# A change to a kernel

A Trainium2 kernel in Tile for eight cores. Each change is traced through the code before it is run; then its result is given, and at the end why.

## The inputs

From the reference program:

~~~python
kernel_name = 'mk_decoder_preln_d1_seqx_r8_404d3a'
~~~

The reference program's inputs, by name, type and shape, before any split over the cores:

~~~text
x: bfloat16 [4, 256, 256]
ctx_2048: bfloat16 [4, 256, 256]
L0_attn_w_qkv: bfloat16 [768, 256]
L0_attn_w_o: bfloat16 [256, 256]
L0_ffn_w1: bfloat16 [1024, 256]
L0_ffn_b1: bfloat16 [1024]
L0_ffn_w2: bfloat16 [256, 1024]
L0_ffn_b2: bfloat16 [256]
~~~

## The kernel

This version passes the check below. Parts that the changes do not touch are left out, as marked.

~~~python
import numpy as np
import ml_dtypes
from concourse import mybir
import concourse.bass as bass
from concourse.libnrt import PhysicalAddress, get_dma_mask_from_physical, logical_to_physical_core_id
A = mybir.AluOpType
F = mybir.ActivationFunctionType
X = mybir.AxisListType.X
f32 = mybir.dt.float32
bf = mybir.dt.bfloat16
i32 = mybir.dt.int32
ET = mybir.EngineType
MAGIC = 12582912.0
NEG = -1.0e9
SC32 = float(1.0 / np.sqrt(np.float32(32.0)))
RLO, RHI = 1.0e-20, 1.0e25
SAFE_BITS = int(np.float32(128 * 24).view(np.int32))
def input_shard_spec():
    return {
        "x": (("core_a", "core_b"), None, None),
        "ctx_2048": (("core_a", "core_b"), None, None),
    }
def kernel(tc, ins, outs):
    nc = tc.nc
    V, S, T, G, SP = nc.vector, nc.scalar, nc.tensor, nc.gpsimd, nc.sync
# ... lines 26 to 35 left out
    for s in range(2):
        for u in range(2):
            c0 = 128 + 256 * u + 128 * s
            cn_np[:, :, c0:c0 + 128] = np.tile(mb_np[:, 64 * u + 32 * s:64 * u + 32 * s + 32, 128 * u:128 * u + 128], (1, 4, 1))
# ... lines 40 to 51 left out
    with (
        tc.tile_pool(name="c", bufs=1) as cp,
        tc.tile_pool(name="w", bufs=2) as wp,
        tc.tile_pool(name="pb", bufs=1, space=bass.MemoryType.PSUM) as pb,
        tc.tile_pool(name="pt", bufs=2, space=bass.MemoryType.PSUM) as pt,
    ):
        def bank(tag, name):
            return pb.tile([128, 512], f32, tag=tag, name=name)
        def tbank(tag, name):
            return pb.tile([128, 8, 128], bf, tag=tag, name=name)
        cpv = lambda d, s: V.tensor_copy(d, s)
        cps = lambda d, s: S.activation(d, s, F.Copy)
        sgn = lambda d, s: S.activation(d, s, F.Sign)
        every = cp.tile([128, 8, 256], bf, name="every")
        mine = cp.tile([128, 256], bf, name="mine")
        with tc.manual_schedule():
            nhalf = cp.tile([128, 2], f32, name="nhalf")
            V.memset(nhalf[:, 0:1], -0.5)
            V.memset(nhalf[:, 1:2], 0.5)
            warm = cp.tile([128, 512], bf, name="warm")
            V.memset(warm[:], 0.0)
            epsb = cp.tile([128, 1], f32, name="epsb")
            V.memset(epsb[:], 1e-5)
            dum = cp.tile([128, 1], f32, name="dum")
            ident_t = cp.tile([128, 128], bf, name="ident_t")
# ... lines 77 to 79 left out
            xa = cp.tile([128, 2, 256], bf, name="xa")
            SP.dma_start(out=xa[:], in_=x[0, :, :].rearrange("(t p) d -> p t d", p=128))
            wq = cp.tile([128, 6, 256], bf, name="wq")
# ... lines 83 to 88 left out
            cst = cp.tile([128, 672], bf, name="cst")
            SP.dma_start(out=cst[:], in_=cn_d[bass.ds(hid, 1), :, :].rearrange("o p k -> (o p) k"))
            xo = cp.tile([128, 256], bf, name="xo")
            cx = cp.tile([128, 256], bf, name="cx")
            def own_rows(q, idx, t, s):
                q.dma_start(out=t[0:64, :], in_=s[0, bass.ds(idx * 64, 64), :])
                q.dma_start(out=t[64:128, :], in_=s[0, bass.ds(192 - idx * 64, 64), :])
            own_rows(SP, hid, cx, ctx)
            own_rows(SP, hid, xo, x)
            wot = cp.tile([128, 2, 256], bf, name="wot")
            SP.dma_start(out=wot[:], in_=wo[:, :].rearrange("(t p) d -> p t d", p=128))
            w1t = cp.tile([128, 8, 256], bf, name="w1t")
            SP.dma_start(out=w1t[:], in_=w1[:, :].rearrange("(t p) d -> p t d", p=128))
            w2t = cp.tile([128, 2, 1024], bf, name="w2t")
            SP.dma_start(out=w2t[:], in_=w2[:, :].rearrange("(t p) d -> p t d", p=128))
            cen_t = cp.tile([128, 2, 259], bf, name="cen_t")
            SP.dma_start(out=cen_t[:], in_=ce_d[:, :, :])
            b1r = cp.tile([128, 1024], bf, name="b1r")
            b2b = cp.tile([128, 256], bf, name="b2b")
            maskb = cp.tile([128, 256], f32, name="maskb")
            wqTz = cp.tile([128, 2, 2, 2, 128], bf, name="wqTz")
            V.memset(wqTz[:], 0.0)
            oneb = cp.tile([128, 1], bf, name="oneb")
            V.memset(oneb[:], 1.0)
            Vs = cp.tile([128, 2, 16, 17], bf, name="Vs")
            V.memset(Vs[:, :, :, 16:17], 1.0)
            cxT = cp.tile([128, 2, 4, 33], bf, name="cxT")
            V.memset(cxT[:, :, :, 32:33], 1.0)
            z = cp.tile([128, 259], bf, name="z")
            zlo = cp.tile([128, 259], bf, name="zlo")
# ... lines 119 to 121 left out
            hh = cp.tile([128, 1029], f32, name="hh")
            V.memset(hh[:, 0:1], float(np.sqrt(1024e-6)))
            V.memset(hh[:, 1028:1029], float(1e-5 * 32 * 1e-3))
            E2 = cp.tile([128, 16, 128], bf, name="E2")
            G.memset(E2[:, :, 0:64], 0.0)
            oneM = cp.tile([128, 128], bf, name="oneM")
            G.memset(oneM[:], 1.0)
            hl = cp.tile([128, 128], bf, name="hl")
# ... lines 130 to 133 left out
            SP.dma_start(out=maskb[:], in_=mask_d[bass.ds(hid, 1), :, :].rearrange("o p k -> (o p) k"))
            def dummy(n, d):
                for i in range(n):
                    T.matmul(d[:], warm[:, 0:128], warm[:], start=True, stop=True)
            dummy(6, bank("s0", "dm"))
            st1 = cp.tile([128, 2, 6], f32, name="st1")
            mv1 = cp.tile([128, 2, 2], f32, name="mv1")
            rr = cp.tile([128, 2], f32, name="rr1")
            def rstd(dst, var):
                lv = wp.tile([128, 2], f32, tag="lv", name="lv")
                n = dst.shape[1]
                S.activation(lv[:, 0:n], var, F.Ln, bias=epsb[:])
                S.activation(dst, lv[:, 0:n], F.Exp, scale=-0.5)
            V.bn_stats(st1[:, 0, :], xa[:, 0, :])
            V.bn_stats(st1[:, 1, :], xa[:, 1, :])
            V.bn_aggr(mv1[:, 0, :], st1[:, 0, :])
            V.bn_aggr(mv1[:, 1, :], st1[:, 1, :])
            xm = cp.tile([128, 2, 256], bf, name="xm")
            for t in range(2):
                V.tensor_scalar(xm[:, t, :], xa[:, t, :], mv1[:, t, 0:1], None, A.subtract)
            rstd(rr[:], mv1[:, :, 1])
            wqT = cp.tile([128, 2, 4, 128], bf, name="wqT")
            def wtr(p, e0):
                for i in range(2):
                    for dt in range(2):
                        T.transpose(p[:, 2 * dt + i, :], wq[:, e0 + i, 128 * dt:128 * dt + 128], ident)
            pqw = tbank("po", "pqw")
            pkw = pt.tile([128, 8, 128], bf, tag="pt", name="pkw")
            pxn = tbank("mm", "pxn")
            wtr(pqw, 0)
            p4 = pqw[:, 0:4, :].rearrange("p (d e) (a b c) -> p d (e a) b c", d=2, b=2, c=16)
            for par in range(2):
                cps(wqTz[:, :, par, :, :].rearrange("p d e (a b c) -> p d (e a) b c", b=2, c=16)[:, :, :, par, :],
# ... lines 167 to 169 left out
            xn = cp.tile([128, 2, 256], bf, name="xn")
            for t in range(2):
                V.tensor_scalar(xn[:, t, :], xm[:, t, :], rr[:, t:t + 1], None, A.mult)
            for t in range(2):
                for dt in range(2):
                    T.transpose(pxn[:, 2 * dt + t, :], xn[:, t, 128 * dt:128 * dt + 128], ident)
            xnT = cp.tile([128, 2, 256], bf, name="xnT")
            xnTo = cp.tile([128, 2, 128], bf, name="xnTo")
            V.tensor_copy(xnT[:].rearrange("p a b -> p (a b)"), pxn[:, 0:4, :].rearrange("p a b -> p (a b)"))
            p4 = pxn[:, 0:4, :].rearrange("p (a t) c -> p a (t c)", t=2)
            V.tensor_copy(xnTo[:, :, 0:64], p4[:, :, bass.ds(hv * 64, 64)])
            V.tensor_copy(xnTo[:, :, 64:128], p4[:, :, bass.ds(192 - hv * 64, 64)])
            sc1 = {}
            def open1(p, n):
                sc1[p] = bank("s%d" % p, "sc1")
                T.matmul(sc1[p][:, 0:128 * n], cst[:, 0:128], ident.unsqueeze(1).broadcast_to((128, n, 128)), start=True, stop=False)
            open1(0, 2)
            open1(1, 2)
            open1(2, 4)
            KT = cp.tile([128, 2, 256], bf, name="KT")
            QTz = cp.tile([128, 2, 2, 128], bf, name="QTz")
            E1 = cp.tile([128, 16, 128], bf, name="E1")
            def kmm(et, pk):
                for dt in range(2):
                    T.matmul(pk[:, 0:256], wqT[:, dt, et, :], xnT[:, dt, :], start=dt == 0, stop=dt == 1)
                cps(KT[:, et, :], pk[:, 0:256])
            def qmm(et, pq):
                for par in range(2):
                    c0 = 128 * par
                    for dt in range(2):
                        T.matmul(pq[:, c0:c0 + 128], wqTz[:, dt, par, et, :], xnTo[:, dt, :], start=dt == 0, stop=dt == 1)
                cpv(QTz[:, et, :, :].rearrange("p a b -> p (a b)"), pq[:, 0:256])
            heads = lambda E: E[:].rearrange("k (e p a) c -> k p e a c", e=2, a=2)
            def masks(sc, p, n, c, u):
                r0 = 32 * p
                for s in range(2):
                    T.matmul(sc[:, 0:n * c].rearrange("p (h j r) -> p h j r", h=n, r=32)[:, :, s, :],
                             cst[r0:r0 + 32, 128 + 256 * u + 128 * s:256 + 256 * u + 128 * s],
                             cst[r0:r0 + 32, 640:672].unsqueeze(1).broadcast_to((32, n, 32)), start=False, stop=s == 1)
            def score1(p, ets, opened=True):
                r0 = 32 * p
                sc = sc1[p] if opened else bank("s%d" % p, "sc1b")
                for i, et in enumerate(ets):
                    T.matmul(sc[:, 256 * i:256 * i + 256], KT[r0:r0 + 32, et, 0:128],
                             QTz[r0:r0 + 32, et, :, :].rearrange("p a b -> p (a b)"), start=not opened, stop=opened and et == ets[-1])
                if not opened:
                    masks(sc, p, 2, 128, 0)
                n = len(ets)
                S.activation(heads(E1)[:, p, ets[0]:ets[0] + n, :, :].rearrange("k e a c -> k e (a c)"),
                             sc[:, 0:256 * n].rearrange("k (e c) -> k e c", e=n), F.Exp, scale=0.25)
            kmm(0, pt.tile([128, 512], f32, tag="pt", name="pk0"))
            qmm(0, pt.tile([128, 512], f32, tag="pt", name="pq0"))
            kmm(1, bank("po", "pk1"))
            qmm(1, bank("mm", "pq1"))
            open1(3, 4)
            score1(0, (0,))
            score1(1, (0,))
            pvw = pt.tile([128, 8, 128], bf, tag="pt", name="pvw")
            wtr(pvw, 4)
            cpv(wqT[:, :, 2:4, :], pvw[:, 0:4, :].rearrange("p (d e) c -> p d e c", d=2))
            score1(2, (0, 1))
            score1(3, (0, 1))
            score1(0, (1,), False)
            score1(1, (1,), False)
            pv = pt.tile([128, 512], f32, tag="pt", name="pv")
            for kt in range(2):
                for dt in range(2):
                    T.matmul(pv[:, 256 * kt:256 * kt + 256], xnT[:, dt, 128 * kt:128 * kt + 128],
                             wqT[:, dt, 2:4, :].rearrange("p a b -> p (a b)"), start=dt == 0, stop=dt == 1)
            V.tensor_copy(Vs[:, :, :, 0:16], pv[:].rearrange("p (k h d) -> p k h d", k=2, h=16))
            w1T = cp.tile([128, 2, 8, 128], bf, name="w1T")
            w2T = cp.tile([128, 8, 2, 128], bf, name="w2T")
            def w1half(dt):
                p = pt.tile([128, 8, 128], bf, tag="pt", name="pw1")
                for t in range(8):
                    T.transpose(p[:, t, :], w1t[:, t, 128 * dt:128 * dt + 128], ident)
                return lambda: sgn(w1T[:, dt, :, :], p[:])
            def w2half(hh):
                p = pt.tile([128, 8, 128], bf, tag="pt", name="pw2")
                for o in range(4):
                    for t in range(2):
                        T.transpose(p[:, 2 * o + t, :], w2t[:, t, 128 * (4 * hh + o):128 * (4 * hh + o) + 128], ident)
                return lambda: sgn(w2T[:, 4 * hh:4 * hh + 4, :, :].rearrange("p a b c -> p (a b) c"), p[:])
            wab = cp.tile([128, 2, 2048], bf, name="wab")
            wsum = cp.tile([128, 2], f32, name="wsum")
            wmean = cp.tile([128, 2], f32, name="wmean")
            wi = cp.tile([128, 2], f32, name="wi")
            def absw(i, src):
                V.tensor_scalar(wab[:, i, :].bitcast(i32), src.bitcast(i32), 0x7FFF7FFF, None, A.bitwise_and)
            def sumw(i, p, k):
                T.matmul(p[:, 0:128], oneM[:], wab[:, i, 128 * k:128 * k + 128], start=k == 0, stop=k == 15)
            absw(0, w1t[:].rearrange("p a b -> p (a b)"))
            pav = bank("mm", "pav")
            av = pav[:, 0:272].rearrange("p (h d) -> p h d", d=17)
            po = bank("po", "po")
            for p in (2, 3, 0, 1):
                r0 = 32 * p
                sc = bank("s%d" % p, "sc2")
                for et in range(2):
                    T.matmul(sc[:, 128 * et:128 * et + 128], KT[r0:r0 + 32, et, 128:256],
                             QTz[r0:r0 + 32, et, :, 64:128], start=et == 0, stop=False)
                masks(sc, p, 4, 64, 1)
                S.activation(heads(E2)[:, p, :, :, 64:128], sc[:, 0:256].rearrange("k (e a c) -> k e a c", e=2, a=2), F.Exp, scale=0.25)
                if p == 3:
                    woT = cp.tile([128, 2, 2, 128], bf, name="woT")
                    pwo = pt.tile([128, 8, 128], bf, tag="pt", name="pwo")
                    for dt in range(2):
                        for t in range(2):
                            T.transpose(pwo[:, 2 * dt + t, :], wot[:, t, 128 * dt:128 * dt + 128], ident)
                    for nb in range(2):
                        T.transpose(pwo[:, 4 + nb, :], cx[:, 128 * nb:128 * nb + 128], ident)
                    cpv(woT[:].rearrange("p a b c -> p (a b c)"), pwo[:, 0:4, :].rearrange("p a b -> p (a b)"))
                    cpv(cxT[:, :, :, 0:32], pwo[:, 4:6, :].rearrange("p n (g c) -> p n g c", g=4))
            T.matmul(po[:, 0:256], ident, xo[:], start=True, stop=False)
            for p in (2, 3, 0, 1):
                for h in (2 * p, 2 * p + 1, 2 * p + 8, 2 * p + 9):
                    T.matmul(av[:, h, :], E1[:, h, :], Vs[:, 0, h, :], start=True, stop=False)
                    T.matmul(av[:, h, :], E2[:, h, :], Vs[:, 1, h, :], start=False, stop=True)
            w1half(0)()
            rc = cp.tile([128, 24], f32, name="rc")
            V.reciprocal(rc[:, 0:16], av[:, :, 16])
            cxa = cp.tile([128, 256], bf, name="cxa")
            V.tensor_tensor(cxa[:].rearrange("p (h d) -> p h d", d=16), av[:, :, 0:16],
                            rc[:, 0:16].unsqueeze(2).broadcast_to((128, 16, 16)), A.mult)
            cxaT = cp.tile([128, 2, 128], bf, name="cxaT")
            def oproj(po, mid=lambda: None):
                p = tbank("s0", "pcx")
                for dt in range(2):
                    T.transpose(p[:, dt, :], cxa[:, 128 * dt:128 * dt + 128], ident)
                cpv(cxaT[:].rearrange("p a b -> p (a b)"), p[:, 0:2, :].rearrange("p a b -> p (a b)"))
                mid()
                for dt in range(2):
                    T.matmul(po[:, 0:256], cxaT[:, dt, :], woT[:, dt, :, :].rearrange("p a b -> p (a b)"), start=False,
                             stop=dt == 1)
            cxr = cp.tile([128, 256], bf, name="cxr")
            mvz = cp.tile([128, 2], f32, name="mvz")
            def wm(i):
                V.tensor_scalar(wmean[:, i:i + 1], wsum[:, i:i + 1], 1.0 / (1024 * 256), 1.0 / 127.0, A.mult, A.mult)
            def ln2(po, first):
                st = wp.tile([128, 6], f32, tag="st", name="st")
                r = wp.tile([128, 1], f32, tag="r", name="r")
                V.bn_stats(st[:], po[:, 0:256])
                V.bn_aggr(mvz[:], st[:])
                if first:
                    rstd(r[:], mvz[:, 1:2])
                else:
                    ve = wp.tile([128, 1], f32, tag="ve", name="ve")
                    V.tensor_scalar(ve[:], mvz[:, 1:2], 1e-5, None, A.add)
                    G.tensor_tensor(r[:], ve[:], nhalf[:, 0:1], A.pow)
                V.tensor_scalar(z[:, 2:258], po[:, 0:256], mvz[:, 0:1], None, A.subtract)
                V.tensor_scalar(cxr[:], cx[:], r[:], None, A.mult)
                if first:
                    V.tensor_reduce(wsum[:, 0:1], pws[:, 0:128], X, A.add)
                V.scalar_tensor_tensor(zlo[:, 2:258], po[:, 0:256], mvz[:, 0:1], z[:, 2:258], A.subtract, A.subtract)
                V.tensor_copy(z[:, 258:259], mvz[:, 0:1])
                V.tensor_tensor(zlo[:, 258:259], mvz[:, 0:1], z[:, 258:259], A.subtract)
                if first:
                    wm(0)
                    V.reciprocal(wi[:, 0:1], wmean[:, 0:1])
                    V.tensor_scalar(wi[:, 1:2], wi[:, 0:1], 1e5, None, A.mult)
# ... lines 330 to 337 left out
            EX = cp.tile([128, 4, 2, 256], bf, name="EX")
            prx = bank("mm", "prx")
            rx = prx[:, 0:264].rearrange("p (m g c) -> p m g c", m=2, g=4)
            xr = cp.tile([128, 2, 4, 32], bf, name="xr")
# ... lines 342 to 349 left out
            sg2a = w2half(0)
            def cen(tag):
                pc = bank(tag, "pc")
                T.matmul(pc[:, 0:259], ident, z[:], start=True, stop=False)
                T.matmul(pc[:, 0:259], ident, zlo[:], start=False, stop=False)
                return pc
            def xadd(pc):
                for mb in range(2):
                    T.matmul(pc[:, 0:259], xr[:, mb, :, :].rearrange("p g c -> p (g c)"), cen_t[:, mb, :], start=False, stop=mb == 1)
# ... lines 359 to 370 left out
            S.activation(dum[:], EX[:, 0, 1, 255:256], F.Gelu)
            V.reciprocal(rc[:, 16:24].rearrange("p (m g) -> p m g", m=2), rx[:, :, :, 32])
            for mb in range(2):
                V.tensor_tensor(xr[:, mb], rx[:, mb, :, 0:32], rc[:, 16 + 4 * mb:20 + 4 * mb].unsqueeze(2).broadcast_to((128, 4, 32)), A.mult)
            xadd(pcs[0])
            xadd(pcs[1])
            pws2 = bank("s0", "pws2")
            for k in range(16):
                sumw(1, pws2, k)
            cl = cp.tile([128, 24], f32, name="cl")
            eq = cp.tile([128, 24], bf, name="eq")
            G.tensor_scalar(cl[:], rc[:], RLO, RHI, A.max, A.min)
            rvs = []
            def ffn(pcs, first):
                pca, pcb = pcs
                am = wp.tile([128, 1], f32, tag="am", name="am")
                V.tensor_reduce(am[:], pca[:, 1:258], X, A.max, apply_absolute_value=True)
                vs = wp.tile([128, 1], f32, tag="vs", name="vs")
                sq = wp.tile([128, 258], bf, tag="sq", name="sq")
# ... lines 390 to 393 left out
                r = wp.tile([128, 1], f32, tag="qr", name="qr")
                V.reciprocal(r[:], am[:])
                sd = wp.tile([128, 1], f32, tag="sd", name="sd")
                G.tensor_tensor(sd[:], vs[:], nhalf[:, 1:2], A.pow)
                t = wp.tile([128, 256], f32, tag="qt", name="qt")
                V.tensor_scalar(t[:], pca[:, 2:258], r[:], 127.0, A.mult, A.mult)
                rw = wp.tile([128, 1], f32, tag="rw", name="rw")
                V.tensor_tensor(rw[:], r[:], wi[:, 0:1], A.mult)
                m2 = wp.tile([128, 1], f32, tag="m2", name="m2")
                V.tensor_copy(m2[:], pca[:, 258:259])
                xq = wp.tile([128, 256], bf, tag="xq", name="xq")
                V.tensor_scalar(xq[:], t[:], MAGIC, MAGIC, A.add, A.subtract)
                ia = wp.tile([128, 1], f32, tag="ia", name="ia")
                a1 = wp.tile([128, 1], f32, tag="a1", name="a1")
                V.tensor_scalar(ia[:], sd[:], rw[:], wi[:, 1:2], A.mult, A.min)
                V.tensor_scalar(hl[:, 0:1], sd[:], rw[:], wi[:, 1:2], A.mult, A.min)
                p = tbank("mm", "pxq")
                for dt in range(2):
                    T.transpose(p[:, dt, :], xq[:, 128 * dt:128 * dt + 128], ident)
                if first:
                    V.tensor_tensor(eq[:], cl[:], rc[:], A.is_equal)
                    pw = pt.tile([128, 512], f32, tag="pt", name="pw")
                    T.matmul(pw[0:1, 0:24], oneb[:], eq[:], start=True, stop=True)
                    fl0 = cp.tile([1, 24], f32, name="fl0")
                    fl = cp.tile([1, 1], f32, name="fl")
                    S.activation(fl0[:], pw[0:1, 0:24], F.Copy, accum_out=fl[:])
                xqT = wp.tile([128, 2, 128], bf, tag="xqT", name="xqT")
                cpv(xqT[:].rearrange("p a b -> p (a b)"), p[:, 0:2, :].rearrange("p a b -> p (a b)"))
                V.tensor_tensor(hl[:, 1:2], ia[:], hl[:, 0:1], A.subtract)
                V.reciprocal(a1[:], ia[:])
                hlT = wp.tile([128, 128], bf, tag="hlT", name="hlT")
                hsq = wp.tile([128, 1025], bf, tag="hsq", name="hsq")
                ssq = wp.tile([128, 2], f32, tag="ssq", name="ssq")
                phs = [bank("po", "ph0"), bank("s2", "ph1")]
                def ff1(c, dt):
                    T.matmul(phs[c][:], xqT[:, dt, :], w1T[:, dt, 4 * c:4 * c + 4, :].rearrange("p a b -> p (a b)"),
                             start=dt == 0, stop=False)
                def ffb(c):
                    T.matmul(phs[c][:], hlT[:], b1r[:, 512 * c:512 * c + 512], start=False, stop=True)
                ph2 = tbank("s3", "ph2")
# ... lines 434 to 441 left out
                xb = wp.tile([128, 256], f32, tag="xb", name="xb")
                V.scalar_tensor_tensor(xb[:], pca[:, 2:258], m2[:], b2b[:], A.add, A.add)
                if first:
                    dummy(12, bank("mm", "dm"))
                if first:
                    V.tensor_reduce(wsum[:, 1:2], pws2[:, 0:128], X, A.add)
                    wm(1)
                for c, (c0, c1) in enumerate(((1, 257), (257, 513), (513, 769), (769, 1025))):
                    p0 = (c0 - 1) % 512
                    S.activation(hh[:, c0:c1], phs[c0 // 513][:, p0:p0 + c1 - c0], F.Gelu, scale=a1[:])
                    if c < 3:
                        V.tensor_reduce(hh[:, 1025 + c:1026 + c], hh[:, c0:c1], X, A.max, apply_absolute_value=True)
                S.activation(hsq[:, 0:769], hh[:, 0:769], F.Square, accum_out=ssq[:, 0:1])
                am2 = wp.tile([128, 1], f32, tag="am2", name="am2")
                V.tensor_reduce(am2[:], hh[:, 769:1029], X, A.max, apply_absolute_value=True)
                r = wp.tile([128, 1], f32, tag="qr", name="qr")
                V.reciprocal(r[:], am2[:])
                r127 = wp.tile([128, 1], f32, tag="r127", name="r127")
                V.tensor_scalar(r127[:], r[:], 127.0, None, A.mult)
                t = wp.tile([128, 1024], f32, tag="qt2", name="qt2")
                hq = wp.tile([128, 1024], bf, tag="hq", name="hq")
                hqT = wp.tile([128, 8, 128], bf, tag="hqT", name="hqT")
                NB, NA = 384, 768
                V.tensor_scalar(t[:, 0:NB], hh[:, 1:1 + NB], r[:], 127.0, A.mult, A.mult)
                V.tensor_scalar(t[:, NB:NA], hh[:, 1 + NB:1 + NA], r[:], 127.0, A.mult, A.mult)
                S.activation(t[:, NA:1024], hh[:, 1 + NA:1025], F.Copy, scale=r127[:], bias=MAGIC)
                V.tensor_scalar(hq[:, 0:NB], t[:, 0:NB], MAGIC, MAGIC, A.add, A.subtract)
                V.tensor_scalar(hq[:, NB:NA], t[:, NB:NA], MAGIC, MAGIC, A.add, A.subtract)
                S.activation(hq[:, NA:1024], t[:, NA:1024], F.Copy, bias=-MAGIC)
                S.activation(hsq[:, 769:1025], hh[:, 769:1025], F.Square, accum_out=ssq[:, 1:2])
                ss = wp.tile([128, 1], f32, tag="ss", name="ss")
                V.tensor_tensor(ss[:], ssq[:, 0:1], ssq[:, 1:2], A.add)
                pa_ = pt.tile([128, 8, 128], bf, tag="pt", name="phqa")
                pb_ = pt.tile([128, 8, 128], bf, tag="pt", name="phqb")
                py = [bank("s3", "py0"), bank("mm", "py1")]
                ga, gb = (0, 1, 2), (6, 7, 3, 4, 5)
                cols = ((0, 176), (176, 256))
                for i, o in enumerate(ga):
                    T.transpose(pa_[:, i, :], hq[:, 128 * o:128 * o + 128], ident)
                cps(hqT[:, 0:3, :].rearrange("p a b -> p (a b)"), pa_[:, 0:3, :].rearrange("p a b -> p (a b)"))
                for i, o in enumerate(gb):
                    T.transpose(pb_[:, i, :], hq[:, 128 * o:128 * o + 128], ident)
                cpv(hqT[:, 3:8, :].rearrange("p a b -> p (a b)"), pb_[:, 0:5, :].rearrange("p a b -> p (a b)"))
                for os in (ga, gb):
                    for t, (c0, c1) in enumerate(cols):
                        for o in os:
                            T.matmul(py[t][:, 0:c1 - c0], hqT[:, (ga + gb).index(o), :],
                                     w2T[:, o, :, :].rearrange("p a b -> p (a b)")[:, c0:c1], start=o == ga[0], stop=o == gb[-1])
                g2 = wp.tile([128, 1], f32, tag="g2", name="g2")
                G.tensor_tensor(g2[:], ss[:], nhalf[:, 0:1], A.pow)
                a2 = wp.tile([128, 1], f32, tag="a2", name="a2")
                V.tensor_scalar(a2[:], am2[:], g2[:], 1e-5, A.mult, A.max)
# ... lines 494 to 500 left out
        with tc.If(rvs[0] < SAFE_BITS):
            for h in range(16):
# ... lines 503 to 506 left out
                sm = wp.tile([128, 256], f32, tag="sm", name="sm")
                V.scalar_tensor_tensor(sm[:], sc[:, 0:256], 0.25, maskb[:], A.mult, A.add)
                nm = wp.tile([128, 1], f32, tag="nm", name="nm")
                V.tensor_reduce(nm[:], sm[:], X, A.max, negate=True)
                e = wp.tile([128, 256], bf, tag="e", name="e")
                su = wp.tile([128, 1], f32, tag="su", name="su")
                S.activation(e[:], sm[:], F.Exp, bias=nm[:], accum_out=su[:])
                rc1 = wp.tile([128, 1], f32, tag="rc", name="rc1")
                V.reciprocal(rc1[:], su[:])
                eT = wp.tile([128, 2, 128], bf, tag="eT", name="eT")
                pe = pt.tile([128, 8, 128], bf, tag="pt", name="pe")
# ... lines 518 to 528 left out
            for g in range(4):
                r0 = 32 * g
                for mb in range(2):
                    sc = bank("s%d" % g, "sc")
                    T.matmul(sc[:, 0:256], z[r0:r0 + 32, 2 + 128 * mb:130 + 128 * mb], cxr[r0:r0 + 32, :], start=True, stop=True)
                    nm = wp.tile([128, 1], f32, tag="nm", name="nm")
                    V.tensor_reduce(nm[:], sc[:, 0:256], X, A.max, negate=True)
                    nms = wp.tile([128, 1], f32, tag="nms", name="nms")
                    V.tensor_scalar(nms[:], nm[:], SC32, None, A.mult)
                    e = wp.tile([128, 256], bf, tag="e", name="e")
                    su = wp.tile([128, 1], f32, tag="su", name="su")
                    S.activation(e[:], sc[:, 0:256], F.Exp, bias=nms[:], scale=SC32, accum_out=su[:])
                    rc1 = wp.tile([128, 1], f32, tag="rc", name="rc1")
                    V.reciprocal(rc1[:], su[:])
                    eT = wp.tile([128, 2, 128], bf, tag="eT", name="eT")
                    pe = pt.tile([128, 8, 128], bf, tag="pt", name="pe")
# ... lines 545 to 583 left out
~~~

## The check

Each version is built for the chip and then run in the instruction-level simulator with its race detector on. The run must end, and the outputs must be finite and agree with the reference within bounds. A version can fail by a data race, a semaphore race, a deadlock, NaN or inf, wrong values, a read of memory that it has not written, or a refusal by the build. The simulator fills memory that was never written with NaN and refuses most reads of bytes that still belong to an earlier tile. Tile gives a tile its slot at its first write; tiles of one tag take their slots in the order in which the code first writes them, while other ready work may be reordered; a deadlock over slots is found when the kernel is built.

## Change 1, to the kernel above

~~~diff
--- before.py
+++ after.py
@@ -70,8 +70,6 @@
             V.memset(nhalf[:, 1:2], 0.5)
             warm = cp.tile([128, 512], bf, name="warm")
             V.memset(warm[:], 0.0)
-            epsb = cp.tile([128, 1], f32, name="epsb")
-            V.memset(epsb[:], 1e-5)
             dum = cp.tile([128, 1], f32, name="dum")
             ident_t = cp.tile([128, 128], bf, name="ident_t")
             ident = ident_t[:]
@@ -122,8 +120,8 @@
             hh = cp.tile([128, 1029], f32, name="hh")
             V.memset(hh[:, 0:1], float(np.sqrt(1024e-6)))
             V.memset(hh[:, 1028:1029], float(1e-5 * 32 * 1e-3))
-            E2 = cp.tile([128, 16, 128], bf, name="E2")
-            G.memset(E2[:, :, 0:64], 0.0)
+            E = cp.tile([128, 49, 64], bf, name="E")
+            G.memset(E[:, 0, :], 0.0)
             oneM = cp.tile([128, 128], bf, name="oneM")
             G.memset(oneM[:], 1.0)
             hl = cp.tile([128, 128], bf, name="hl")
@@ -136,16 +134,20 @@
                 for i in range(n):
                     T.matmul(d[:], warm[:, 0:128], warm[:], start=True, stop=True)
             dummy(6, bank("s0", "dm"))
-            st1 = cp.tile([128, 2, 6], f32, name="st1")
+            st1 = cp.tile([128, 2, 9], f32, name="st1")
+            st2 = cp.tile([128, 9], f32, name="st2")
+            for t in (st1[:, 0, :], st1[:, 1, :], st2[:]):
+                V.memset(t[:, 6:8], 0.0)
+                V.memset(t[:, 8:9], 256e-5)
             mv1 = cp.tile([128, 2, 2], f32, name="mv1")
             rr = cp.tile([128, 2], f32, name="rr1")
             def rstd(dst, var):
                 lv = wp.tile([128, 2], f32, tag="lv", name="lv")
                 n = dst.shape[1]
-                S.activation(lv[:, 0:n], var, F.Ln, bias=epsb[:])
+                S.activation(lv[:, 0:n], var, F.Ln)
                 S.activation(dst, lv[:, 0:n], F.Exp, scale=-0.5)
-            V.bn_stats(st1[:, 0, :], xa[:, 0, :])
-            V.bn_stats(st1[:, 1, :], xa[:, 1, :])
+            V.bn_stats(st1[:, 0, 0:6], xa[:, 0, :])
+            V.bn_stats(st1[:, 1, 0:6], xa[:, 1, :])
             V.bn_aggr(mv1[:, 0, :], st1[:, 0, :])
             V.bn_aggr(mv1[:, 1, :], st1[:, 1, :])
             xm = cp.tile([128, 2, 256], bf, name="xm")
@@ -159,7 +161,7 @@
                         T.transpose(p[:, 2 * dt + i, :], wq[:, e0 + i, 128 * dt:128 * dt + 128], ident)
             pqw = tbank("po", "pqw")
             pkw = pt.tile([128, 8, 128], bf, tag="pt", name="pkw")
-            pxn = tbank("mm", "pxn")
+            pxs = [tbank("mm", "pxl"), tbank("s3", "pxh")]
             wtr(pqw, 0)
             p4 = pqw[:, 0:4, :].rearrange("p (d e) (a b c) -> p d (e a) b c", d=2, b=2, c=16)
             for par in range(2):
@@ -172,71 +174,85 @@
                 V.tensor_scalar(xn[:, t, :], xm[:, t, :], rr[:, t:t + 1], None, A.mult)
             for t in range(2):
                 for dt in range(2):
-                    T.transpose(pxn[:, 2 * dt + t, :], xn[:, t, 128 * dt:128 * dt + 128], ident)
+                    T.transpose(pxs[t][:, dt, :], xn[:, t, 128 * dt:128 * dt + 128], ident)
             xnT = cp.tile([128, 2, 256], bf, name="xnT")
             xnTo = cp.tile([128, 2, 128], bf, name="xnTo")
-            V.tensor_copy(xnT[:].rearrange("p a b -> p (a b)"), pxn[:, 0:4, :].rearrange("p a b -> p (a b)"))
-            p4 = pxn[:, 0:4, :].rearrange("p (a t) c -> p a (t c)", t=2)
-            V.tensor_copy(xnTo[:, :, 0:64], p4[:, :, bass.ds(hv * 64, 64)])
-            V.tensor_copy(xnTo[:, :, 64:128], p4[:, :, bass.ds(192 - hv * 64, 64)])
+            V.tensor_copy(xnTo[:, :, 0:64], pxs[0][:, 0:2, bass.ds(hv * 64, 64)])
+            V.tensor_copy(xnT[:, :, 0:128], pxs[0][:, 0:2, :])
+            V.tensor_copy(xnTo[:, :, 64:128], pxs[1][:, 0:2, bass.ds(64 - hv * 64, 64)])
+            cps(xnT[:, :, 128:256], pxs[1][:, 0:2, :])
             sc1 = {}
             def open1(p, n):
                 sc1[p] = bank("s%d" % p, "sc1")
                 T.matmul(sc1[p][:, 0:128 * n], cst[:, 0:128], ident.unsqueeze(1).broadcast_to((128, n, 128)), start=True, stop=False)
             open1(0, 2)
             open1(1, 2)
-            open1(2, 4)
             KT = cp.tile([128, 2, 256], bf, name="KT")
             QTz = cp.tile([128, 2, 2, 128], bf, name="QTz")
-            E1 = cp.tile([128, 16, 128], bf, name="E1")
-            def kmm(et, pk):
+            def kmm(et, p, k0, k1):
                 for dt in range(2):
-                    T.matmul(pk[:, 0:256], wqT[:, dt, et, :], xnT[:, dt, :], start=dt == 0, stop=dt == 1)
-                cps(KT[:, et, :], pk[:, 0:256])
+                    T.matmul(p, wqT[:, dt, et, :], xnT[:, dt, k0:k1], start=dt == 0, stop=dt == 1)
             def qmm(et, pq):
                 for par in range(2):
                     c0 = 128 * par
                     for dt in range(2):
                         T.matmul(pq[:, c0:c0 + 128], wqTz[:, dt, par, et, :], xnTo[:, dt, :], start=dt == 0, stop=dt == 1)
-                cpv(QTz[:, et, :, :].rearrange("p a b -> p (a b)"), pq[:, 0:256])
-            heads = lambda E: E[:].rearrange("k (e p a) c -> k p e a c", e=2, a=2)
-            def masks(sc, p, n, c, u):
+            def masks(sc, p, n, c, u, last=True):
                 r0 = 32 * p
                 for s in range(2):
-                    T.matmul(sc[:, 0:n * c].rearrange("p (h j r) -> p h j r", h=n, r=32)[:, :, s, :],
+                    T.matmul(sc.rearrange("p (h j r) -> p h j r", h=n, r=32)[:, :, s, :],
                              cst[r0:r0 + 32, 128 + 256 * u + 128 * s:256 + 256 * u + 128 * s],
-                             cst[r0:r0 + 32, 640:672].unsqueeze(1).broadcast_to((32, n, 32)), start=False, stop=s == 1)
-            def score1(p, ets, opened=True):
+                             cst[r0:r0 + 32, 640:672].unsqueeze(1).broadcast_to((32, n, 32)), start=False, stop=last and s == 1)
+            def slo(sc, p, et, start, stop):
                 r0 = 32 * p
-                sc = sc1[p] if opened else bank("s%d" % p, "sc1b")
-                for i, et in enumerate(ets):
-                    T.matmul(sc[:, 256 * i:256 * i + 256], KT[r0:r0 + 32, et, 0:128],
-                             QTz[r0:r0 + 32, et, :, :].rearrange("p a b -> p (a b)"), start=not opened, stop=opened and et == ets[-1])
-                if not opened:
-                    masks(sc, p, 2, 128, 0)
-                n = len(ets)
-                S.activation(heads(E1)[:, p, ets[0]:ets[0] + n, :, :].rearrange("k e a c -> k e (a c)"),
-                             sc[:, 0:256 * n].rearrange("k (e c) -> k e c", e=n), F.Exp, scale=0.25)
-            kmm(0, pt.tile([128, 512], f32, tag="pt", name="pk0"))
-            qmm(0, pt.tile([128, 512], f32, tag="pt", name="pq0"))
-            kmm(1, bank("po", "pk1"))
-            qmm(1, bank("mm", "pq1"))
-            open1(3, 4)
-            score1(0, (0,))
-            score1(1, (0,))
+                T.matmul(sc, KT[r0:r0 + 32, et, 0:128], QTz[r0:r0 + 32, et, :, :].rearrange("p a b -> p (a b)"), start=start, stop=stop)
+            def exps(p, b0, n, sc):
+                S.activation(E[:, 1 + 12 * p + b0:1 + 12 * p + b0 + n, :].rearrange("k b r -> k (b r)"), sc[:, 0:64 * n], F.Exp, scale=0.25)
+            pk0 = pt.tile([128, 512], f32, tag="pt", name="pk0")
+            kmm(0, pk0[:, 0:128], 0, 128)
+            cps(KT[:, 0, 0:128], pk0[:, 0:128])
+            pq0 = pt.tile([128, 512], f32, tag="pt", name="pq0")
+            qmm(0, pq0)
+            cps(QTz[:, 0, 0, :], pq0[:, 0:128])
+            cpv(QTz[:, 0, 1, :], pq0[:, 128:256])
+            pk1 = bank("po", "pk1")
+            kmm(1, pk1[:, 0:256], 0, 256)
+            kmm(0, pk1[:, 256:384], 128, 256)
+            cps(KT[:, 0, 128:256], pk1[:, 256:384])
+            cpv(KT[:, 1, :], pk1[:, 0:256])
+            pq1 = bank("mm", "pq1")
+            qmm(1, pq1)
+            cpv(QTz[:, 1, :, :].rearrange("p a b -> p (a b)"), pq1[:, 0:256])
+            for p in (2, 3):
+                sc1[p] = bank("s%d" % p, "sc1")
+            for p in range(4):
+                slo(sc1[p][:, 0:256], p, 0, p > 1, p < 2)
+                if p > 1:
+                    masks(sc1[p][:, 0:256], p, 2, 128, 0)
+                exps(p, 0, 4, sc1[p])
             pvw = pt.tile([128, 8, 128], bf, tag="pt", name="pvw")
             wtr(pvw, 4)
             cpv(wqT[:, :, 2:4, :], pvw[:, 0:4, :].rearrange("p (d e) c -> p d e c", d=2))
-            score1(2, (0, 1))
-            score1(3, (0, 1))
-            score1(0, (1,), False)
-            score1(1, (1,), False)
+            def second(p):
+                r0 = 32 * p
+                sc = bank("s%d" % p, "sc2")
+                slo(sc[:, 0:256], p, 1, True, False)
+                for et in range(2):
+                    T.matmul(sc[:, 256 + 128 * et:384 + 128 * et], KT[r0:r0 + 32, et, 128:256],
+                             QTz[r0:r0 + 32, et, :, 64:128], start=False, stop=False)
+                masks(sc[:, 0:256], p, 2, 128, 0, False)
+                masks(sc[:, 256:512], p, 4, 64, 1)
+                exps(p, 4, 8, sc)
+            second(0)
+            second(1)
             pv = pt.tile([128, 512], f32, tag="pt", name="pv")
             for kt in range(2):
                 for dt in range(2):
                     T.matmul(pv[:, 256 * kt:256 * kt + 256], xnT[:, dt, 128 * kt:128 * kt + 128],
                              wqT[:, dt, 2:4, :].rearrange("p a b -> p (a b)"), start=dt == 0, stop=dt == 1)
             V.tensor_copy(Vs[:, :, :, 0:16], pv[:].rearrange("p (k h d) -> p k h d", k=2, h=16))
+            second(2)
+            second(3)
             w1T = cp.tile([128, 2, 8, 128], bf, name="w1T")
             w2T = cp.tile([128, 8, 2, 128], bf, name="w2T")
             def w1half(dt):
@@ -258,39 +274,31 @@
                 V.tensor_scalar(wab[:, i, :].bitcast(i32), src.bitcast(i32), 0x7FFF7FFF, None, A.bitwise_and)
             def sumw(i, p, k):
                 T.matmul(p[:, 0:128], oneM[:], wab[:, i, 128 * k:128 * k + 128], start=k == 0, stop=k == 15)
+            woT = cp.tile([128, 2, 2, 128], bf, name="woT")
+            pwo = pt.tile([128, 8, 128], bf, tag="pt", name="pwo")
+            for dt in range(2):
+                for t in range(2):
+                    T.transpose(pwo[:, 2 * dt + t, :], wot[:, t, 128 * dt:128 * dt + 128], ident)
+            for nb in range(2):
+                T.transpose(pwo[:, 4 + nb, :], cx[:, 128 * nb:128 * nb + 128], ident)
+            cpv(woT[:].rearrange("p a b c -> p (a b c)"), pwo[:, 0:4, :].rearrange("p a b -> p (a b)"))
             absw(0, w1t[:].rearrange("p a b -> p (a b)"))
             pav = bank("mm", "pav")
             av = pav[:, 0:272].rearrange("p (h d) -> p h d", d=17)
             po = bank("po", "po")
-            for p in (2, 3, 0, 1):
-                r0 = 32 * p
-                sc = bank("s%d" % p, "sc2")
-                for et in range(2):
-                    T.matmul(sc[:, 128 * et:128 * et + 128], KT[r0:r0 + 32, et, 128:256],
-                             QTz[r0:r0 + 32, et, :, 64:128], start=et == 0, stop=False)
-                masks(sc, p, 4, 64, 1)
-                S.activation(heads(E2)[:, p, :, :, 64:128], sc[:, 0:256].rearrange("k (e a c) -> k e a c", e=2, a=2), F.Exp, scale=0.25)
-                if p == 3:
-                    woT = cp.tile([128, 2, 2, 128], bf, name="woT")
-                    pwo = pt.tile([128, 8, 128], bf, tag="pt", name="pwo")
-                    for dt in range(2):
-                        for t in range(2):
-                            T.transpose(pwo[:, 2 * dt + t, :], wot[:, t, 128 * dt:128 * dt + 128], ident)
-                    for nb in range(2):
-                        T.transpose(pwo[:, 4 + nb, :], cx[:, 128 * nb:128 * nb + 128], ident)
-                    cpv(woT[:].rearrange("p a b c -> p (a b c)"), pwo[:, 0:4, :].rearrange("p a b -> p (a b)"))
-                    cpv(cxT[:, :, :, 0:32], pwo[:, 4:6, :].rearrange("p n (g c) -> p n g c", g=4))
             T.matmul(po[:, 0:256], ident, xo[:], start=True, stop=False)
-            for p in (2, 3, 0, 1):
-                for h in (2 * p, 2 * p + 1, 2 * p + 8, 2 * p + 9):
-                    T.matmul(av[:, h, :], E1[:, h, :], Vs[:, 0, h, :], start=True, stop=False)
-                    T.matmul(av[:, h, :], E2[:, h, :], Vs[:, 1, h, :], start=False, stop=True)
+            for p in range(4):
+                for i in range(4):
+                    h, b = 8 * (i // 2) + 2 * p + i % 2, 1 + 12 * p
+                    T.matmul(av[:, h, :], E[:, b + 2 * i:b + 2 * i + 2, :], Vs[:, 0, h, :], start=True, stop=False)
+                    T.matmul(av[:, h, :], E[:, 0:b + 9 + i:b + 8 + i, :], Vs[:, 1, h, :], start=False, stop=True)
             w1half(0)()
             rc = cp.tile([128, 24], f32, name="rc")
             V.reciprocal(rc[:, 0:16], av[:, :, 16])
             cxa = cp.tile([128, 256], bf, name="cxa")
             V.tensor_tensor(cxa[:].rearrange("p (h d) -> p h d", d=16), av[:, :, 0:16],
                             rc[:, 0:16].unsqueeze(2).broadcast_to((128, 16, 16)), A.mult)
+            cpv(cxT[:, :, :, 0:32], pwo[:, 4:6, :].rearrange("p n (g c) -> p n g c", g=4))
             cxaT = cp.tile([128, 2, 128], bf, name="cxaT")
             def oproj(po, mid=lambda: None):
                 p = tbank("s0", "pcx")
@@ -306,16 +314,13 @@
             def wm(i):
                 V.tensor_scalar(wmean[:, i:i + 1], wsum[:, i:i + 1], 1.0 / (1024 * 256), 1.0 / 127.0, A.mult, A.mult)
             def ln2(po, first):
-                st = wp.tile([128, 6], f32, tag="st", name="st")
                 r = wp.tile([128, 1], f32, tag="r", name="r")
-                V.bn_stats(st[:], po[:, 0:256])
-                V.bn_aggr(mvz[:], st[:])
+                V.bn_stats(st2[:, 0:6], po[:, 0:256])
+                V.bn_aggr(mvz[:], st2[:])
                 if first:
                     rstd(r[:], mvz[:, 1:2])
                 else:
-                    ve = wp.tile([128, 1], f32, tag="ve", name="ve")
-                    V.tensor_scalar(ve[:], mvz[:, 1:2], 1e-5, None, A.add)
-                    G.tensor_tensor(r[:], ve[:], nhalf[:, 0:1], A.pow)
+                    G.tensor_tensor(r[:], mvz[:, 1:2], nhalf[:, 0:1], A.pow)
                 V.tensor_scalar(z[:, 2:258], po[:, 0:256], mvz[:, 0:1], None, A.subtract)
                 V.tensor_scalar(cxr[:], cx[:], r[:], None, A.mult)
                 if first:
@@ -370,16 +375,22 @@
             dummy(2, bank("s3", "dm"))
             S.activation(dum[:], EX[:, 0, 1, 255:256], F.Gelu)
             V.reciprocal(rc[:, 16:24].rearrange("p (m g) -> p m g", m=2), rx[:, :, :, 32])
+            cl = cp.tile([128, 24], f32, name="cl")
+            eq = cp.tile([128, 24], bf, name="eq")
+            G.tensor_scalar(cl[:], rc[:], RLO, RHI, A.max, A.min)
             for mb in range(2):
                 V.tensor_tensor(xr[:, mb], rx[:, mb, :, 0:32], rc[:, 16 + 4 * mb:20 + 4 * mb].unsqueeze(2).broadcast_to((128, 4, 32)), A.mult)
+            V.tensor_tensor(eq[:], cl[:], rc[:], A.is_equal)
             xadd(pcs[0])
             xadd(pcs[1])
+            pw = bank("s3", "pw")
+            T.matmul(pw[0:1, 0:24], oneb[:], eq[:], start=True, stop=True)
+            fl0 = cp.tile([1, 24], f32, name="fl0")
+            fl = cp.tile([1, 1], f32, name="fl")
+            S.activation(fl0[:], pw[0:1, 0:24], F.Copy, accum_out=fl[:])
             pws2 = bank("s0", "pws2")
             for k in range(16):
                 sumw(1, pws2, k)
-            cl = cp.tile([128, 24], f32, name="cl")
-            eq = cp.tile([128, 24], bf, name="eq")
-            G.tensor_scalar(cl[:], rc[:], RLO, RHI, A.max, A.min)
             rvs = []
             def ffn(pcs, first):
                 pca, pcb = pcs
@@ -407,23 +418,16 @@
                 a1 = wp.tile([128, 1], f32, tag="a1", name="a1")
                 V.tensor_scalar(ia[:], sd[:], rw[:], wi[:, 1:2], A.mult, A.min)
                 V.tensor_scalar(hl[:, 0:1], sd[:], rw[:], wi[:, 1:2], A.mult, A.min)
+                V.tensor_tensor(hl[:, 1:2], ia[:], hl[:, 0:1], A.subtract)
                 p = tbank("mm", "pxq")
                 for dt in range(2):
                     T.transpose(p[:, dt, :], xq[:, 128 * dt:128 * dt + 128], ident)
-                if first:
-                    V.tensor_tensor(eq[:], cl[:], rc[:], A.is_equal)
-                    pw = pt.tile([128, 512], f32, tag="pt", name="pw")
-                    T.matmul(pw[0:1, 0:24], oneb[:], eq[:], start=True, stop=True)
-                    fl0 = cp.tile([1, 24], f32, name="fl0")
-                    fl = cp.tile([1, 1], f32, name="fl")
-                    S.activation(fl0[:], pw[0:1, 0:24], F.Copy, accum_out=fl[:])
                 xqT = wp.tile([128, 2, 128], bf, tag="xqT", name="xqT")
                 cpv(xqT[:].rearrange("p a b -> p (a b)"), p[:, 0:2, :].rearrange("p a b -> p (a b)"))
-                V.tensor_tensor(hl[:, 1:2], ia[:], hl[:, 0:1], A.subtract)
                 V.reciprocal(a1[:], ia[:])
                 hlT = wp.tile([128, 128], bf, tag="hlT", name="hlT")
                 hsq = wp.tile([128, 1025], bf, tag="hsq", name="hsq")
-                ssq = wp.tile([128, 2], f32, tag="ssq", name="ssq")
+                ss = wp.tile([128, 1], f32, tag="ss", name="ss")
                 phs = [bank("po", "ph0"), bank("s2", "ph1")]
                 def ff1(c, dt):
                     T.matmul(phs[c][:], xqT[:, dt, :], w1T[:, dt, 4 * c:4 * c + 4, :].rearrange("p a b -> p (a b)"),
@@ -442,7 +446,7 @@
                 xb = wp.tile([128, 256], f32, tag="xb", name="xb")
                 V.scalar_tensor_tensor(xb[:], pca[:, 2:258], m2[:], b2b[:], A.add, A.add)
                 if first:
-                    dummy(12, bank("mm", "dm"))
+                    dummy(11, bank("mm", "dm"))
                 if first:
                     V.tensor_reduce(wsum[:, 1:2], pws2[:, 0:128], X, A.add)
                     wm(1)
@@ -451,7 +455,7 @@
                     S.activation(hh[:, c0:c1], phs[c0 // 513][:, p0:p0 + c1 - c0], F.Gelu, scale=a1[:])
                     if c < 3:
                         V.tensor_reduce(hh[:, 1025 + c:1026 + c], hh[:, c0:c1], X, A.max, apply_absolute_value=True)
-                S.activation(hsq[:, 0:769], hh[:, 0:769], F.Square, accum_out=ssq[:, 0:1])
+                S.activation(hsq[:], hh[:, 0:1025], F.Square, accum_out=ss[:])
                 am2 = wp.tile([128, 1], f32, tag="am2", name="am2")
                 V.tensor_reduce(am2[:], hh[:, 769:1029], X, A.max, apply_absolute_value=True)
                 r = wp.tile([128, 1], f32, tag="qr", name="qr")
@@ -461,32 +465,25 @@
                 t = wp.tile([128, 1024], f32, tag="qt2", name="qt2")
                 hq = wp.tile([128, 1024], bf, tag="hq", name="hq")
                 hqT = wp.tile([128, 8, 128], bf, tag="hqT", name="hqT")
-                NB, NA = 384, 768
+                NB, NA = 384, 640
                 V.tensor_scalar(t[:, 0:NB], hh[:, 1:1 + NB], r[:], 127.0, A.mult, A.mult)
                 V.tensor_scalar(t[:, NB:NA], hh[:, 1 + NB:1 + NA], r[:], 127.0, A.mult, A.mult)
                 S.activation(t[:, NA:1024], hh[:, 1 + NA:1025], F.Copy, scale=r127[:], bias=MAGIC)
                 V.tensor_scalar(hq[:, 0:NB], t[:, 0:NB], MAGIC, MAGIC, A.add, A.subtract)
                 V.tensor_scalar(hq[:, NB:NA], t[:, NB:NA], MAGIC, MAGIC, A.add, A.subtract)
                 S.activation(hq[:, NA:1024], t[:, NA:1024], F.Copy, bias=-MAGIC)
-                S.activation(hsq[:, 769:1025], hh[:, 769:1025], F.Square, accum_out=ssq[:, 1:2])
-                ss = wp.tile([128, 1], f32, tag="ss", name="ss")
-                V.tensor_tensor(ss[:], ssq[:, 0:1], ssq[:, 1:2], A.add)
-                pa_ = pt.tile([128, 8, 128], bf, tag="pt", name="phqa")
-                pb_ = pt.tile([128, 8, 128], bf, tag="pt", name="phqb")
                 py = [bank("s3", "py0"), bank("mm", "py1")]
-                ga, gb = (0, 1, 2), (6, 7, 3, 4, 5)
+                gs = (((0, 1, 2), cpv, tbank("s0", "phqa")), ((3, 4), cps, tbank("po", "phqb")), ((5, 6, 7), cpv, tbank("s2", "phqc")))
                 cols = ((0, 176), (176, 256))
-                for i, o in enumerate(ga):
-                    T.transpose(pa_[:, i, :], hq[:, 128 * o:128 * o + 128], ident)
-                cps(hqT[:, 0:3, :].rearrange("p a b -> p (a b)"), pa_[:, 0:3, :].rearrange("p a b -> p (a b)"))
-                for i, o in enumerate(gb):
-                    T.transpose(pb_[:, i, :], hq[:, 128 * o:128 * o + 128], ident)
-                cpv(hqT[:, 3:8, :].rearrange("p a b -> p (a b)"), pb_[:, 0:5, :].rearrange("p a b -> p (a b)"))
-                for os in (ga, gb):
+                for os, cpy, p in gs:
+                    for i, o in enumerate(os):
+                        T.transpose(p[:, i, :], hq[:, 128 * o:128 * o + 128], ident)
+                    cpy(hqT[:, os[0]:os[-1] + 1, :].rearrange("p a b -> p (a b)"), p[:, 0:len(os), :].rearrange("p a b -> p (a b)"))
+                for os, _, _ in gs:
                     for t, (c0, c1) in enumerate(cols):
                         for o in os:
-                            T.matmul(py[t][:, 0:c1 - c0], hqT[:, (ga + gb).index(o), :],
-                                     w2T[:, o, :, :].rearrange("p a b -> p (a b)")[:, c0:c1], start=o == ga[0], stop=o == gb[-1])
+                            T.matmul(py[t][:, 0:c1 - c0], hqT[:, o, :],
+                                     w2T[:, o, :, :].rearrange("p a b -> p (a b)")[:, c0:c1], start=o == 0, stop=o == 7)
                 g2 = wp.tile([128, 1], f32, tag="g2", name="g2")
                 G.tensor_tensor(g2[:], ss[:], nhalf[:, 0:1], A.pow)
                 a2 = wp.tile([128, 1], f32, tag="a2", name="a2")
~~~

### Trace

1. The diff in order, without judgement.
 - `epsb` goes.
 - `E1` and `E2` become one `E` [128,49,64] with block 0 zeroed.
 - `st1` widens to 9 columns, and `st2` replaces `st`; `rstd` loses its bias.
 - `pxn` splits into `pxs` on tags mm and s3.
 - `open1(2,4)` and `open1(3,4)` go; `slo`, `exps` and `second` replace `score1` and the old `sc2` loop.
 - `KT` and `QTz` are filled piecewise by S and V.
 - `pwo` moves forward, and its `cxT` copy moves back behind `cxa`.
 - The PV loop indexes `E`.
 - `cl` and the `eq` tile move up, and the `is_equal` into `eq`, `pw`, `fl0` and `fl` move ahead of `ffn`, with `pw` on s3.
 - `hl[:, 1:2]` moves up, and `ssq` becomes one `ss`.
 - `NA` becomes 640; the hq transposes form three groups on s0, po and s2.

2. Statistics. `V.memset(t[:, 6:8], 0.0)` and `V.memset(t[:, 8:9], 256e-5)` write columns 6 to 8; `bn_stats` writes 0 to 5, so `bn_aggr` reads nine written values. Does the third triple act as epsilon? With triples of (count, mean, count times variance), count 0 adds no weight and no mean, and variance gains 256e-5/256 = 1e-5. The Trainium skill does not say how the triples are laid out. A triple holding plain variance with count 0 would merely drop 1e-5 against the variance, a tiny relative change for ordinary rows. `G.tensor_tensor(r[:], mvz[:, 1:2], ...)` on the fallback uses the same folded variance. No printed line still names `epsb`.

3. `pxs`. For t=0 the transposes write `pxs[0][:, 0:2, :]` as (dt, row), and for t=1 `pxs[1]`. `xnT[:, :, 0:128]` and `[128:256]` keep the dt order. The old high offset was `192 - hv * 64`; less 128 it is `64 - hv * 64`. `own_rows` pairs 64-row pieces idx and 3-idx, so two halves exist: hv=0 gives 64, hv=1 gives 0, both inside 128. V and S both read the s3 bank. Could they collide? Tile serializes any same-bank pair of two engines within a tensor, so the S copy is ordered against the V copy. Closed.

4. K and Q projections. `pk0` holds keys 0:128 of et 0. `pk1` takes `kmm(1)` in 0:256, then `kmm(0)` in 256:384. The second group's start clears the bits of the whole bank, as the Trainium skill's PSUM page states, but data stays and the first group is already finished. All four pieces, `KT[:,0,0:128]`, `KT[:,0,128:256]`, `KT[:,1,:]` and both `QTz` parities per et, are written before use. The S and V copies out of `pk1` and of `pq0` share a bank and are serialized likewise.

5. First scores. p=0,1: `open1` starts columns 0:256, and `slo(..., False, True)` adds. p=2,3: `slo` starts and `masks` adds with stop at s=1. With n=2, c=128, the view has j=4 and only j 0 and 1 are masked, as in the old unopened path. s3 was held by `pxh`, read by V and S before `sc1[3]` is first written. Clean.

6. `second(p)`. `slo` with start writes 0:256, clearing bits over the bank. The et loop then writes 256:384 and 384:512 with `start=False`: bits there are clear, so it overwrites. `masks(sc[:, 0:256], ..., False)` adds on set bits; `masks(sc[:, 256:512], p, 4, 64, 1)` has j=2 and covers all of it. Every matmul here uses row tile p and the bank s_p, so no two row tiles race in one bank. 512 fp32 columns are exactly 2 KiB.

7. Block indices of `E`. `exps(p,0,4)` writes b..b+3 with b=1+12p; `exps(p,4,8)` writes b+4..b+11. Columns 0:64 of the low part are et 0, a 0, first half. PV trip p=0, i=0: h=0, blocks 1,2, then slice 0:10:9, blocks 0 and 9. Block 9 is b+8 = et 0, a 0 high. Middle, p=1, i=2: b=13, h=10, blocks 17,18 (et 1, a 0), then 0:24:23, blocks 0 and 23; 23 = b+10, et 1, a 0. Last, p=3, i=3: b=37, h=15, blocks 43,44, then 0:49:48, blocks 0 and 48. 48 is the last block. Each stop admits two elements only. Block 0 comes from `G.memset(E[:, 0, :], 0.0)`, which supplies the zero half of the old E2.

8. Is a stationary operand of [128,2,64] legal? It is 128 columns with dim 0 as partitions and element steps after it, which the SBUF page's operand form admits. The strided one steps up to 48*64 = 3072 elements, below the 16-bit limit. The engine page's column-step range governs fast weight load; whether the builder dislikes a two-dim stationary is not stated. Residual doubt stays here.

9. Tag pt, two slots: pkw A, pk0 B, pq0 A, pvw B, pv A, pwo B, pw1 A. If the next pt tile takes B, it waits for the delayed `cpv(cxT...)`, which waits on V work fed by av; av needs only matmuls already issued. No cycle. pav on mm follows pq1, and po follows pk1, both read before.

10. The flag. `G.tensor_scalar(cl[:], rc[:], ...)` follows both reciprocals, so all 24 columns are written. `pw` takes s3 after `dummy(2, bank("s3","dm"))`, and its S read precedes `ph2` on s3. The tags of `pcs` are left out, but a live pcs tile on s3 would already have blocked that dummy. `fl` is now an outer name, visible inside `ffn`. The line that consumes it is left out.

11. `ffn` (partly left out). `hl[:, 1:2]` follows `ia` and `hl[:, 0:1]`. `hh` over 0:1025 is fully written by the memset and four Gelu pieces; `ss` equals the old sum. `t` and `hq` cover 0:384, 384:640, 640:1024, feeding chunks 0-2, 3-4, 5-7. `hqT` is indexed by o directly. py starts at o=0, first in order, and stops at o=7, last. s0 held `pws2`, read by `V.tensor_reduce` before; po and s2 held ph0 and ph1, read by Gelu before; s3 held ph2, and mm the dummy. Nothing circular, and the fallback takes the same tags in the same order.

12. Weighing. No fault was met. The riskiest new access is `E[:, 0:b + 9 + i:b + 8 + i, :]`; `E[:, 0, :]` zeroed and the block count in `exps` close it. Next is the nine-column `bn_aggr`, which is harmless for values under either reading of the triple. The remaining risk is a builder rule on the stationary shape or the odd triple count. The forecast is a pass.

Verdict before the run: it passes the check (chance of passing: 83 in 100).

### Result

The version was refused by the build.

~~~text
AssertionError: matmul: the stationary operand (lhsT) lowers to [[3136, 128], [576, 2], [1, 64]], which must be a [K, M] pattern with exactly one free dimension (got 3 dims including the partition dim); slice or rearrange lhsT so its free dims merge (the compiler back end: "RHS AP can only have one free dimension")
~~~

## Why change 1 failed

Another version passed the same check. Against the failing version:

~~~diff
--- before.py
+++ after.py
@@ -288,10 +288,12 @@
             po = bank("po", "po")
             T.matmul(po[:, 0:256], ident, xo[:], start=True, stop=False)
             for p in range(4):
-                for i in range(4):
-                    h, b = 8 * (i // 2) + 2 * p + i % 2, 1 + 12 * p
-                    T.matmul(av[:, h, :], E[:, b + 2 * i:b + 2 * i + 2, :], Vs[:, 0, h, :], start=True, stop=False)
-                    T.matmul(av[:, h, :], E[:, 0:b + 9 + i:b + 8 + i, :], Vs[:, 1, h, :], start=False, stop=True)
+                hs = [(i, 8 * (i // 2) + 2 * p + i % 2, 1 + 12 * p) for i in range(4)]
+                for i, h, b in hs:
+                    T.matmul(av[0:64, h, :], E[:, b + 2 * i, :], Vs[:, 0, h, :], start=p == 0 and i == 0, stop=p == 3 and i == 3)
+                    T.matmul(av[64:128, h, :], E[:, b + 2 * i + 1, :], Vs[:, 0, h, :], start=p == 0 and i == 0, stop=False)
+                for i, h, b in hs:
+                    T.matmul(av[64:128, h, :], E[:, b + 8 + i, :], Vs[:, 1, h, :], start=False, stop=p == 3 and i == 3)
             w1half(0)()
             rc = cp.tile([128, 24], f32, name="rc")
             V.reciprocal(rc[:, 0:16], av[:, :, 16])
~~~

The rule comes from the message: a stationary operand must be `[K, M]` with exactly one free dimension.

`E` is `[128, 49, 64]`, so one partition row is 49 × 64 = 3136 elements, the message's first step. On the first trip, p = 0 and i = 0, `b` is 1, and `E[:, 0:b + 9 + i:b + 8 + i, :]` becomes `E[:, 0:10:9, :]`: blocks 0 and 9. Their distance is 9 × 64 = 576, against a block length of 64. The dimensions `[576, 2]` and `[1, 64]` therefore cannot merge, and the assertion fires there. The matmul just before it uses `E[:, 1:3, :]`, two adjacent blocks that merge into `[1, 128]`, so it is not the one named. In the kernel before the change, `E1[:, h, :]` and `E2[:, h, :]` were each one contiguous run of 128.

The repair cures this. Each stationary operand is a single block such as `E[:, b + 8 + i, :]`, 64 columns, and the output is split into `av[0:64, h, :]` and `av[64:128, h, :]`. High keys now add only to the upper half, so block 0 is no longer needed in this product. With `start` set only at p = 0, i = 0, later heads do not clear bits that an open head still needs.

On a chip. The build refuses this version, so no program exists and nothing reaches a chip.

The trace in hindsight. Step 8 went wrong. It reached the right access and then let it through: "It is 128 columns with dim 0 as partitions and element steps after it, which the SBUF page's operand form admits." That page describes the general form of an operand with several dimensions. It names the stationary operand among its measured reads with a later step of one row. The step treated `[128,2,64]` as one question, where the printed code holds two: `E[:, b + 2 * i:b + 2 * i + 2, :]` merges to one run, and the strided slice does not.

Step 7 had already computed the numbers that separate them, blocks 1 and 2 against 0 and 9. Multiplying the gap by 64 gives 576, unequal to 64, so the operand stays at two free dimensions. The replaced code used only stationary operands with one free dimension. Step 8 did keep a doubt about the builder, but step 12 ranked it as residual and stated "No fault was met". Step 12 also named the strided slice as the riskiest access and closed it by the zeroed block and the block count, neither of which bears on whether its free dimensions merge. The counts in step 7 are right.

To carry over. When a change replaces a contiguous matmul stationary operand by a slice over blocks, work out whether its free dimensions merge into one step; a gap between blocks that differs from the block length makes the build refuse it.
